# A change to a kernel

A Trainium2 kernel in Tile. Each change is traced through the code before it is run; then its result is given, and at the end why.

## The inputs

The reference program's inputs, by name, type and shape:

~~~text
x: float32 [8, 256, 512]
ctx_2048: float32 [8, 256, 512]
L0_xattn_Wq: float32 [512, 512]
L0_xattn_Wk: float32 [128, 512]
L0_xattn_Wv: float32 [128, 512]
L0_xattn_Wfc: float32 [512, 512]
L0_xattn_bfc: float32 [512]
L0_ffn_gate_weight: float32 [8, 512]
L0_ffn_gate_w: float32 [8, 352, 512]
L0_ffn_up_w: float32 [8, 352, 512]
L0_ffn_down_w: float32 [8, 512, 352]
L0_ffn_sh_gate_w: float32 [704, 512]
L0_ffn_sh_up_w: float32 [704, 512]
L0_ffn_sh_down_w: float32 [512, 704]
~~~

## The kernel

This version passes the check below. Parts that the changes do not touch are left out, as marked.

~~~python
from contextlib import ExitStack
import concourse.bass as bass
import concourse.tile as tile
from concourse import mybir
from concourse.masks import make_identity
from concourse._compat import with_exitstack
F32 = mybir.dt.float32
I32 = mybir.dt.int32
ENG = mybir.EngineType
AF = mybir.ActivationFunctionType
ALU = mybir.AluOpType
AX = mybir.AxisListType
P = 128
B, S, D = 8, 256, 512
NT = B * S
NTT = NT // P
NC = D // P
QC = S // P
H, KVH, HD = 32, 8, 16
GH = H // KVH
NG = KVH // 4
KA = HD + 1
N_EXP, F = 8, 352
FS = 704
SCH = [(5, FS - 5 * P)] + [(k, P) for k in range(5)]
FCH = [(0, 128), (128, 128), (256, 96)]
TB = 512
NTB = NT // TB
TOP_K = 2
S_R = NT + P
R = P // 2
N_FULL = 30
N_HALF = N_EXP // 2
RUN_FULL, RUN_HALF = 24, 3
N_PLAN = N_FULL + N_HALF
W = 528
W_ID = D + N_EXP
EPS = 1e-5
PSUM = bass.MemoryType.PSUM
LAG = 4
UNITS = 8
DEEP = 5
@with_exitstack
def xattn_ffn(
    ctx: ExitStack,
    tc: tile.TileContext,
    x: bass.AP,
    ctxT: bass.AP,
    wq: bass.AP,
    wkv: bass.AP,
    wfc: bass.AP,
    bfc: bass.AP,
    wgate: bass.AP,
    wsg: bass.AP,
    wsd: bass.AP,
    wgu: bass.AP,
    wd: bass.AP,
    out: bass.AP,
):
    nc = tc.nc
    ctx.enter_context(tc.manual_schedule(engines={ENG.PE, ENG.Activation, ENG.DVE, ENG.SP}))
    keep = ctx.enter_context(tc.tile_pool(name="keep", bufs=1))
    dram = ctx.enter_context(tc.tile_pool(name="dram", bufs=1, space=bass.MemoryType.DRAM))
    ps_m = ctx.enter_context(tc.tile_pool(name="ps_m", bufs=3, space=PSUM))
    right = ctx.enter_context(ExitStack())
    left = ctx.enter_context(ExitStack())
    ident = keep.tile([P, P], F32, name="ident")
    make_identity(nc, ident)
    t_exp = keep.tile([P, N_PLAN], I32, name="t_exp")
    t_row = keep.tile([P, N_PLAN], I32, name="t_row")
    t_one = keep.tile([P, N_PLAN, N_EXP], F32, name="t_one")
    t_all = keep.tile([P, 1], I32, name="t_all")
    t_end = keep.tile([P, N_EXP], I32, name="t_end")
    blank = dram.tile([R, W], F32, name="blank")
    rows = dram.tile([N_EXP * S_R + P, W], F32, name="rows")
    feed = Shared(right, tc, ps_m, wsg, wsd, out)
    tail = attention(
        left, tc, ps_m, feed, x, ctxT, wq, wkv, wfc, bfc, wgate, out, ident,
        rows, t_exp, t_row, t_one, t_all, t_end, blank,
    )
    left.close()
    routed(ctx, tc, ps_m, wgu, wd, ident, rows, t_exp, t_row, t_one, t_all, t_end, blank, out, tail, right)
class Shared:
    TOTAL = (11 + 2 * 3) * 2 * 0.88
    def __init__(self, ph, tc, ps_m, wsg, wsd, out):
        self.nc, self.ps_m, self.wsg, self.wsd, self.out = tc.nc, ps_m, wsg, wsd, out
        wp = ph.enter_context(tc.tile_pool(name="wsh", bufs=1, side="right"))
        self.sums = ph.enter_context(tc.tile_pool(name="sums", bufs=2, side="right"))
        act = ph.enter_context(tc.tile_pool(name="act", bufs=1, side="right"))
        self.work = ph.enter_context(tc.tile_pool(name="sg", bufs=2, side="right"))
        self.gu = {
            k: wp.tile([P, NC, 2 * n if n == P else P], F32, name=f"gu_w{k}") for k, n in SCH
        }
        self.down = wp.tile([P, len(SCH), D], F32, name="down")
        self.hT, self.acc = {}, {}
        self.act = act.tile([P, len(SCH), S], F32, name="act")
        self.nc.gpsimd.memset(self.act[SCH[0][1] :, SCH[0][0]], 0.0)
    def load(self):
        nc = self.nc
        for k, n in SCH:
            nc.sync.dma_start(self.gu[k], self.wsg[:, :, 2 * P * k : 2 * P * k + 2 * n])
            yield
        nc.sync.dma_start(self.down, self.wsd)
        yield
    def pieces(self, b):
        nc, ps_m = self.nc, self.ps_m
        hT = self.hT.pop(b)
        act = self.act
        for k, n in SCH:
            ps = ps_m.tile([P, 2, S], F32, tag="m", name=f"gu{b}_{k}")
# ... lines 111 to 122 left out
            sg = self.work.tile([P, S], F32, tag="sg", name=f"sg{b}_{k}")
# ... lines 124 to 128 left out
        for q in range(QC):
            ps = ps_m.tile([P, D], F32, tag="m", name=f"o{b}_{q}")
# ... lines 131 to 144 left out
class Stage:
    def __init__(self, pieces, total, start, due, *after, urgent=False):
        self.pieces, self.total, self.start, self.due = pieces, total, start, due
        self.after, self.urgent = after, urgent
        self.cost, self.over, self.open, self.rest, self.free = 0.0, False, False, 0.0, False
    def step(self):
        piece = next(self.pieces, None)
        if piece is None:
            self.over, self.open, self.free = True, False, False
            return 0.0
        cost, self.open, self.rest, *free = piece
        self.free = bool(free)
        self.cost += cost
        return cost
    def may(self):
        return all(s.over for s in self.after)
    def ready(self):
        return self.rest <= 0 and self.may()
    def ahead(self, now):
        return self.cost / self.total - (now - self.start) / (self.due - self.start)
class Gate:
    over = False
class Others:
    def __init__(self):
        self.stages, self.open, self.cuts = [], [], 0
    def add(self, *stage, **kind):
        s = Stage(*stage, **kind)
        self.stages.append(s)
        return s
    def passed(self, cost, but=None):
        for s in self.stages:
            if s is not but:
                s.rest -= cost
    def step(self, s):
        if self.open and s is not self.open[-1]:
            if s.urgent and not self.open[-1].urgent and self.cuts < 2:
                self.cuts += 1
            else:
                s = self.open[-1]
        cost = s.step()
        self.passed(cost, s)
        if s in self.open:
            self.open.remove(s)
        if s.open:
            self.open.append(s)
        if not self.open:
            self.cuts = 0
        if s.over:
            self.stages.remove(s)
        return cost
    def free(self):
        for s in self.stages[:]:
            while s.free and s.ready():
                s.step()
                if s.over:
                    self.stages.remove(s)
    def fill(self, now, least, most, warm=None):
        done = 0.0
        while done < most:
            self.free()
            some = [s for s in self.stages if s.ready()]
            if some:
                s = min(some, key=lambda s: s.ahead(now))
                if done >= least and s.ahead(now) > 0:
                    break
                done += self.step(s)
            elif warm and done < least:
                warm()
                self.passed(0.44)
                done += 0.44
            else:
                break
        self.free()
    def finish(self, s):
        while not s.over:
            self.free()
            if s.over:
                break
            some = [t for t in self.stages if t.ready()]
            if s.ready():
                self.step(s)
            elif some:
                self.step(min(some, key=lambda t: t.ahead(t.due)))
            else:
                some = [t for t in self.stages if t.may()]
                t = min(some, key=lambda t: t.rest)
                self.passed(t.rest)
                self.step(t)
class Copies:
    def __init__(self, nc):
        self.by = {"ACT": nc.scalar.copy, "DVE": nc.vector.tensor_copy}
        self.free = "ACT"
    def __call__(self, dst, src):
        self.by[self.free](dst, src)
def alone(tc, dma):
    tc.declare_no_dep(dma, group="rows", reason="no two of them write the same row")
    tc.add_to_no_dep_group("rows", dma)
def routed(ctx, tc, ps_m, wgu, wd, ident, rows, t_exp, t_row, t_one, t_all, t_end, blank, out, tail, right):
    nc = tc.nc
    weights = ctx.enter_context(tc.tile_pool(name="weights", bufs=1, reuse_waits="tile"))
    early = ctx.enter_context(tc.tile_pool(name="early", bufs=2, reuse_waits="tile"))
    ps_g = ctx.enter_context(tc.tile_pool(name="ps_g", bufs=2, space=PSUM, reuse_waits="tile"))
    ps_y = ctx.enter_context(tc.tile_pool(name="ps_y", bufs=1, space=PSUM, reuse_waits="tile"))
    wgu_all = weights.tile([P, N_EXP, NC, 2 * F], F32, name="wgu_all")
    wd_all = weights.tile([P, N_EXP, len(FCH), D], F32, name="wd_all")
    because = "worked out on the chip, at most N_EXP - 1 and N_EXP * S_R"
    def value(table, i, engine, top, p=0):
        return nc.values_load(
            table[p : p + 1, i : i + 1],
            engines=(engine,),
            min_val=0,
            max_val=top,
            skip_runtime_bounds_check_because=because,
        )
    def up_weights(e):
        nc.sync.dma_start(wgu_all[:, e], wgu[e])
    def down_weights(e):
        nc.sync.dma_start(wd_all[:, e], wd[e])
    xs, xTs, acts, aTs, exps, w1s, ids = {}, {}, {}, {}, {}, {}, {}
    def load(i):
        xs[i] = early.tile([P, W], F32, tag="xs", bufs=3, name=f"xs{i}")
        k = i - N_EXP
        step = R if k >= N_FULL else P
        for p in range(0, P, step):
            first = i * S_R if k < 0 else value(t_row, k, ENG.SP, N_EXP * S_R, p)
            nc.sync.dma_start(xs[i][p : p + step], rows[bass.ds(first, step), :])
    def second(i):
        e = value(t_exp, i - N_EXP, ENG.SP, N_EXP - 1, R)
        nc.sync.dma_start(wgu_2, wgu[bass.ds(e, 1)].rearrange("o p c f -> p (o c) f"))
        nc.sync.dma_start(wd_2, wd[bass.ds(e, 1)].rearrange("o p c d -> p (o c) d"))
    def turn(i):
        row = xs.pop(i)
        ps = ps_m.tile([P, NC, P], F32, tag="m", name=f"rx{i}")
        for c in range(NC):
            nc.tensor.transpose(ps[:, c], row[:, c * P : (c + 1) * P], ident)
        xTs[i] = early.tile([P, NC, P], F32, tag="xT", name=f"rxT{i}")
        nc.scalar.copy(xTs[i], ps)
        w1s[i] = early.tile([P, 1], F32, tag="w1", bufs=5, name=f"rw1_{i}")
        if i < N_EXP:
            nc.vector.tensor_copy(w1s[i], row[:, D + i : D + i + 1])
        else:
            wt = early.tile([P, N_EXP], F32, tag="wt", name=f"rw{i}")
            nc.vector.tensor_mul(wt, row[:, D : D + N_EXP], t_one[:, i - N_EXP])
            nc.vector.tensor_reduce(w1s[i], wt, AX.X, ALU.add)
        ids[i] = []
        for part, _ in halves(i, None, None):
            to = early.tile([P, 1], I32, tag=f"id{part.start}", bufs=6, name=f"rid{i}_{part.start}")
            to = to[: part.stop - part.start]
            nc.vector.tensor_copy(to, row[part, W_ID : W_ID + 1].bitcast(I32))
            ids[i].append(to)
    def halves(i, w, w_2):
        if i < N_EXP + N_FULL:
            return [(slice(0, P), w)]
        return [(slice(0, R), w), (slice(R, P), w_2)]
    def up(i):
        e = exps[i] = i if i < N_EXP else value(t_exp, i - N_EXP, ENG.PE, N_EXP - 1)
        gu = [ps_g.tile([P, F], F32, tag=f"g{k}", name=f"rg{i}_{k}") for k in range(2)]
        xT = xTs.pop(i)
        for k in range(2):
            for c in range(NC):
                f = slice(k * F, (k + 1) * F)
                w = wgu_all[:, bass.ds(e, 1), c, f].rearrange("p o f -> p (o f)")
                for part, w in halves(i, w, wgu_2[:, c, f]):
                    nc.tensor.matmul(
                        gu[k][part],
                        lhsT=xT[:, c, part],
                        rhs=w,
                        start=(c == 0),
                        stop=(c == NC - 1),
                    )
        sg = work.tile([P, F], F32, tag="sg", name=f"rsg{i}")
        nc.scalar.activation(sg, gu[0], AF.Silu)
        acts[i] = work.tile([P, F], F32, tag="act", name=f"ract{i}")
        nc.vector.tensor_mul(acts[i], gu[1], sg)
    def turn_act(i):
        a = acts.pop(i)
        ps = ps_m.tile([P, len(FCH), P], F32, tag="m", name=f"ra{i}")
        for fc, (f0, fn) in enumerate(FCH):
            nc.tensor.transpose(ps[:fn, fc], a[:, f0 : f0 + fn], ident)
        aT = aTs[i] = work.tile([P, len(FCH), P], F32, tag="aT", name=f"raT{i}")
        nc.vector.tensor_copy(aT[:, :2], ps[:, :2])
        nc.vector.tensor_copy(aT[: FCH[2][1], 2], ps[: FCH[2][1], 2])
    def down(i):
        e = exps.pop(i)
        o = ps_y.tile([P, D], F32, tag="y", name=f"ro{i}")
        aT = aTs.pop(i)
        for fc, (_, fn) in enumerate(FCH):
            w = wd_all[:fn, bass.ds(e, 1), fc].rearrange("p o d -> p (o d)")
            for part, w in halves(i, w, wd_2[:fn, fc]):
                nc.tensor.matmul(
                    o[part],
                    lhsT=aT[:fn, fc, part],
                    rhs=w,
                    start=(fc == 0),
                    stop=(fc == len(FCH) - 1),
                )
        y = work.tile([P, D], F32, tag="y", bufs=3, name=f"ry{i}")
        nc.vector.tensor_scalar(y, o, w1s.pop(i), None, ALU.mult)
        for to, (part, _) in zip(ids.pop(i), halves(i, None, None)):
            nc.gpsimd.indirect_dma_start(
                out=out,
                out_offset=bass.IndirectOffsetOnAxis(ap=to, axis=0),
                in_=y[part],
                in_offset=None,
                compute_op=ALU.add,
            )
    up_weights(0)
    down_weights(0)
    for i in range(3):
        load(i)
# ... lines 355 to 357 left out
    for e in range(N_EXP):
        to = value(t_end, e, ENG.SP, N_EXP * S_R)
        alone(tc, nc.sync.dma_start(rows[bass.ds(to, R), :], blank).ins)
    while tail.cost < 0.8 * tail.total:
        tail.step()
    turn(0)
    while not tail.over:
        tail.step()
    right.close()
    work = ctx.enter_context(
        tc.tile_pool(name="rwork", bufs=2, side="right", reuse_waits="tile")
    )
    others = ctx.enter_context(
        tc.tile_pool(name="others", bufs=1, side="right", reuse_waits="tile")
    )
    wgu_2 = others.tile([P, NC, 2 * F], F32, name="wgu_2")
    wd_2 = others.tile([P, len(FCH), D], F32, name="wd_2")
    def run(tiles):
        halfs = [n for n, i in enumerate(tiles) if i >= N_EXP + N_FULL]
        seconds = [0 if len(tiles) < N_EXP else N_EXP - 3, *(n + 3 for n in halfs)]
        for n, i in enumerate([*tiles, None]):
            if 3 <= n + 2 < len(tiles):
                load(tiles[n + 2])
            if i is not None and i + 3 < N_EXP:
                up_weights(i + 3)
                down_weights(i + 3)
            for k, at in zip(halfs, seconds):
                if at == n:
                    second(tiles[k])
            if n + 1 < len(tiles):
                turn(tiles[n + 1])
            if i is not None:
                up(i)
            if n > 0:
                down(tiles[n - 1])
            if i is not None:
                turn_act(i)
    full = [N_EXP + k for k in range(N_FULL)]
    half = [N_EXP + N_FULL + k for k in range(N_HALF)]
    tiles = [*range(N_EXP), *full[:RUN_FULL]]
    for k in range(RUN_HALF):
        tiles.insert(N_EXP + 4 + 7 * k, half[k])
    run(tiles)
    more = nc.values_load(
        t_all[0:1, 0:1],
# ... lines 403 to 405 left out
    )
    tiles = [*full[RUN_FULL:], *half[RUN_HALF:]]
    with tc.If(more > 1):
        for i in tiles[:3]:
            load(i)
        turn(tiles[0])
        run(tiles)
def attention(
    ph, tc, ps_m, feed, x, ctxT, wq, wkv, wfc, bfc, wgate, out, ident,
    rows, t_exp, t_row, t_one, t_all, t_end, blank,
):
    nc = tc.nc
    cp = ph.enter_context(tc.tile_pool(name="aconst", bufs=1))
    p1 = ph.enter_context(tc.tile_pool(name="p1", bufs=1))
    p2 = ph.enter_context(tc.tile_pool(name="p2", bufs=2))
    p3 = ph.enter_context(tc.tile_pool(name="p3", bufs=DEEP))
    small = ph.enter_context(tc.tile_pool(name="small", bufs=2))
    late = ph.enter_context(tc.tile_pool(name="late", bufs=1))
    ps_s = ph.enter_context(tc.tile_pool(name="ps_s", bufs=1, space=PSUM))
    ps_av = ph.enter_context(tc.tile_pool(name="ps_av", bufs=1, space=PSUM))
    nc.scalar.preload_act_table_set("exp_and_others")
    before = late.tile([P, P], F32, name="before")
    ones = late.tile([P, P], F32, name="ones")
# ... lines 429 to 438 left out
    numbers = late.tile([P, N_EXP + NTT], I32, name="numbers")
    nc.gpsimd.iota(numbers[:, :N_EXP], pattern=[[S_R, N_EXP]], base=0, channel_multiplier=0)
    nc.gpsimd.iota(numbers[:, N_EXP:], pattern=[[P, NTT]], base=0, channel_multiplier=1)
    first = late.tile([P, N_EXP], F32, name="first")
    nc.vector.tensor_copy(first, numbers[:, :N_EXP])
    ints = late.tile([P, NTT + N_PLAN], I32, name="ints")
# ... lines 445 to 455 left out
    least = late.tile([P, NTT], F32, name="least")
    n_t = late.tile([P, N_PLAN], F32, name="n_t")
    nc.gpsimd.tensor_copy(least, ints[:, :NTT])
    nc.gpsimd.tensor_copy(n_t, ints[:, NTT:])
    count = late.tile([P, N_EXP], F32, name="count")
    nc.gpsimd.memset(count, 0.0)
    empty = small.tile([P, W], F32, tag="row", bufs=4, name="empty")
# ... lines 463 to 466 left out
    mhalf = late.tile([P, QC], F32, name="mhalf")
    nc.gpsimd.memset(mhalf, -0.5)
    lower = late.tile([P, N_EXP, N_EXP], F32, name="lower")
# ... lines 470 to 480 left out
    vs = [cp.tile([P, QC, KVH, 32], F32, name=f"v{i}") for i in range(DEEP)]
    for i, t in enumerate(vs):
        (nc.gpsimd if i else nc.vector).memset(t, 1.0)
    kTs = [cp.tile([P, NG, S], F32, name=f"kT{i}") for i in range(DEEP)]
    for i, t in enumerate(kTs):
        (nc.gpsimd if i else nc.vector).memset(t, 1.0)
    def load_tiles(pool, b, key, bufs):
        tiles = []
        for q in range(QC):
            if pool:
                t = pool.tile([P, D], F32, tag=f"{key}{q}", bufs=bufs, name=f"{key}{b}_{q}")
            else:
                t = feed.down[:, q]
            nc.sync.dma_start(t, x[(b * QC + q) * P : (b * QC + q + 1) * P, :])
            tiles.append(t)
        return tiles
    def load_batch(b):
        xt = load_tiles(None if b == 1 else p2, b, "x", 1)
        cT = p2.tile([P, NC, S], F32, tag="cT", name=f"cT{b}")
        nc.sync.dma_start(cT, ctxT[b])
        return xt, cT
    loaded = {0: load_batch(0)}
    wkv_sb = cp.tile([P, NC, 2 * KVH * HD], F32, name="wkv_sb")
    nc.scalar.dma_start(wkv_sb, wkv)
    wq_sb = cp.tile([P, NC, D], F32, name="wq_sb")
    nc.sync.dma_start(wq_sb, wq)
    loaded[1] = load_batch(1)
    bfc_sb = cp.tile([P, D], F32, name="bfc_sb")
    wg_sb = cp.tile([P, NC, 32], F32, name="wg_sb")
    nc.gpsimd.memset(wg_sb, 0.0)
    chunks = cp.tile([P, N_EXP], F32, name="chunks")
# ... lines 512 to 522 left out
    wfc_sb = cp.tile([P, NC, D], F32, name="wfc_sb")
    def moments(mv, tile_, q, key):
        st = small.tile([P, 6], F32, tag="st", name=f"st{key}_{q}")
        nc.vector.bn_stats(st, tile_)
        nc.vector.bn_aggr(mv[:, q], st)
    def deviation(mv, b, key):
        rstd = small.tile([P, QC], F32, tag=f"rstd{key}", name=f"rstd{key}{b}")
        nc.vector.tensor_scalar(rstd, mv[:, :, 1], EPS, None, ALU.add)
        nc.gpsimd.tensor_tensor(rstd, rstd, mhalf, ALU.pow)
        return rstd
    def centred(dst, src, mv, rstd, q):
        nc.vector.tensor_scalar(
            dst, src, mv[:, q, 0:1], rstd[:, q : q + 1], ALU.subtract, ALU.mult
        )
    def transposed(row, dst, name):
        ps = ps_m.tile([P, NC, P], F32, tag="m", name=name)
        for c in range(NC):
            nc.tensor.transpose(ps[:, c], row[:, c * P : (c + 1) * P], ident)
        copy(dst, ps)
    copy = Copies(nc)
    qTs, os_, to_route = {}, {}, {}
    def normed(b):
        yield 0, False, 3.0 if b > 2 else 0, True
        xt, _ = loaded[b]
        mv = small.tile([P, QC, 2], F32, tag="mva", name=f"mva{b}")
        for q in range(QC):
            moments(mv, xt[q], q, f"a{b}")
        rstd = deviation(mv, b, "a")
        yield 0, False, 2.0, True
        for q in range(QC):
            centred(xt[q], xt[q], mv, rstd, q)
        yield 0, False, 0, True
    def project(b):
        xt, cT = loaded.pop(b)
        v, kT = vs[b % DEEP], kTs[b % DEEP]
        ps = ps_m.tile([P, 2 * S], F32, tag="m", name=f"pkv{b}")
        for c in range(NC):
            nc.tensor.matmul(
                ps[:, :S],
                lhsT=wkv_sb[:, c, : KVH * HD],
                rhs=cT[:, c],
                start=(c == 0),
                stop=(c == NC - 1),
            )
            if c % 2:
                yield 0.88, True, 0
        for kc in range(QC):
            for c in range(NC):
                nc.tensor.matmul(
                    ps[:, S + kc * P : S + (kc + 1) * P],
                    lhsT=cT[:, c, kc * P : (kc + 1) * P],
                    rhs=wkv_sb[:, c, KVH * HD :],
                    start=(c == 0),
                    stop=(c == NC - 1),
                )
            if kc == 0:
                yield 0.88, True, 0
        k = p1.tile([P, S], F32, tag="k", name=f"k{b}")
        copy(k, ps[:, :S])
        copy(
            v[:, :, :, :HD], ps[:, S:].rearrange("p (q g d) -> p q g d", q=QC, d=HD)
        )
        def put(G, dma):
            for r in range(4):
                g = 4 * G + r
                dma.dma_start(kT[32 * r : 32 * r + HD, G], k[g * HD : (g + 1) * HD])
        put(0, nc.sync)
        if b > 0:
            put(1, nc.sync)
        yield 0.88, False, 0
        xT = p1.tile([P, NC, S], F32, tag="xT", name=f"xT{b}")
        for q in range(QC):
            transposed(xt[q], xT[:, :, q * P : (q + 1) * P], f"tx{b}_{q}")
            yield 0.44, False, 0.8 * q
        if b == 0:
            put(1, nc.scalar)
        nxt = b + 1 if b > 0 else 2
        if nxt < B and nxt not in loaded and b != 1:
            loaded[nxt] = load_batch(nxt)
            there[nxt].over = True
        qT = qTs[b] = p3.tile([P, NG, GH, S], F32, tag="qT", name=f"qT{b}")
        q = p1.tile([P, NG, 2, S], F32, tag="q", name=f"q{b}")
        for G in range(NG):
            ps = ps_m.tile([P, 2, S], F32, tag="m", name=f"pq{b}_{G}")
            for i in range(2):
                part = slice((2 * G + i) * P, (2 * G + i + 1) * P)
                for c in range(NC):
                    nc.tensor.matmul(
                        ps[:, i],
                        lhsT=wq_sb[:, c, part],
                        rhs=xT[:, c],
                        start=(c == 0),
                        stop=(c == NC - 1),
                    )
                    if c == 1 or (c == NC - 1 and i == 0):
                        yield 0.88, True, 0
            copy(q[:, G], ps)
            done = slice(G, G + 1) if b == 0 else slice(0, NG if G == NG - 1 else 0)
            for i in range(2):
# ... lines 622 to 628 left out
    def unit(k):
        b, k = divmod(k, UNITS)
        G, k = divmod(k, UNITS // NG)
        return b, G, k // QC * 2, k % QC
    def maxima(k):
        b, G, j0, qc = unit(k)
        qT, kT = qTs[b], kTs[b % DEEP]
        ps = ps_s.tile([P, 4, 2, S], F32, tag="s", name=f"s1_{b}_{G}_{qc}_{j0}")
# ... lines 637 to 646 left out
        if qc == 0:
            nms[b, G, j0] = small.tile([P, QC, 4, 2], F32, tag="nm", bufs=3, name=f"nm{b}_{G}_{j0}")
        nc.vector.tensor_reduce(nms[b, G, j0][:, qc], ps, AX.X, ALU.max, negate=True)
    def place(k):
        b, G, j0, _ = unit(k)
        nm = nms.pop((b, G, j0))
        ps = ps_m.tile([P, S], F32, tag="m", name=f"tn{b}_{G}_{j0}")
        for qc in range(QC):
            nc.tensor.transpose(
                ps[: 2 * 4, qc * P : (qc + 1) * P], nm[:, qc].rearrange("p r j -> p (r j)"), ident
            )
        row = small.tile([2 * 4, S], F32, tag="nmT", bufs=1, name=f"nmT{b}_{G}_{j0}")
        nc.scalar.copy(row, ps[: 2 * 4])
        under = qTs[b].rearrange("(r x) g j s -> r x g j s", x=32)[:, HD, G, j0 : j0 + 2]
        nc.scalar.dma_start(under, row)
    def weights(k):
        b, G, j0, kc = unit(k)
        if k % UNITS == 0:
            os_[b] = p2.tile([P, NC, S], F32, tag="o", name=f"o{b}")
        qT, kT = qTs[b], kTs[b % DEEP]
        ps = ps_s.tile([P, 4, 2, S], F32, tag="s", name=f"s2_{b}_{G}_{kc}_{j0}")
# ... lines 668 to 676 left out
        ex = p2.tile([P, 4, 2, S], F32, tag="ex", name=f"ex{b}_{G}_{kc}_{j0}")
        nc.scalar.activation(ex, ps, AF.Exp, scale=HD**-0.5)
        return ex
    avs = {}
    def values(k, ex):
        b, G, j0, kc = unit(k)
        if kc == 0:
            avs[k] = ps_av.tile([P, 2, S], F32, tag="av", name=f"av{b}_{G}_{j0}")
# ... lines 685 to 695 left out
    def divide(b, G, j0, av):
        turned = p2.tile([P, 2, S // 32, 32], F32, tag="avt", bufs=1, name=f"avt{b}_{G}_{j0}")
# ... lines 698 to 700 left out
        rec = small.tile([P, 2, S // 32, 1], F32, tag="rec", name=f"rec{b}_{G}_{j0}")
        nc.vector.reciprocal(rec, turned[:, :, :, HD : HD + 1])
        both = p2.tile([P, S // 32, 2, HD], F32, tag="both", bufs=1, name=f"both{b}_{G}_{j0}")
# ... lines 704 to 711 left out
    def close(b):
# ... lines 713 to 717 left out
        mv = small.tile([P, QC, 2], F32, tag="mvf", name=f"mvf{b}")
        for qc in range(QC):
            ps = ps_m.tile([P, D], F32, tag="m", name=f"fc{b}_{qc}")
# ... lines 721 to 737 left out
        for qc in range(QC):
            n = small.tile([P, W], F32, tag="row", bufs=4, name=f"lnf{b}_{qc}")
# ... lines 740 to 742 left out
        hT = feed.hT[b] = feed.sums.tile([P, NC, S], F32, tag="hT", name=f"hT{b}")
# ... lines 744 to 747 left out
    def ranks(s, n, name):
        shape = [P, QC, n, n]
        mine, other = s.unsqueeze(3).to_broadcast(shape), s.unsqueeze(2).to_broadcast(shape)
        gt = small.tile(shape, F32, tag=f"gt{n}", bufs=1, name=f"gt{name}")
        nc.vector.tensor_tensor(gt, other, mine, ALU.is_gt)
        eq = small.tile(shape, F32, tag=f"eq{n}", bufs=1, name=f"eq{name}")
        nc.vector.tensor_tensor(eq, other, mine, ALU.is_equal)
        nc.vector.tensor_mul(eq, eq, lower[:, :n, :n].unsqueeze(1).to_broadcast(shape))
        nc.vector.tensor_add(gt, gt, eq)
        rank = small.tile([P, QC, n], F32, tag=f"rank{n}", bufs=2, name=f"rank{name}")
        nc.vector.tensor_reduce(rank, gt, AX.X, ALU.add)
        return rank
    def router(b, rest):
        hT, n_rows = to_route.pop(b)
        ps = ps_m.tile([P, S], F32, tag="m", name=f"lc{b}")
# ... lines 763 to 766 left out
        parts = small.tile([P, S], F32, tag="parts", bufs=1, name=f"parts{b}")
        copy(parts, ps)
        yield 0.6, False, 1.2
        ps = ps_m.tile([P, QC, N_EXP], F32, tag="m", name=f"lg{b}")
# ... lines 771 to 779 left out
        top = small.tile([P, QC, 1], F32, tag="top", name=f"top{b}")
        nc.vector.tensor_reduce(top, ps, AX.X, ALU.max)
        s = small.tile(shape, F32, tag="score", name=f"score{b}")
# ... lines 783 to 785 left out
        total = small.tile([P, QC, 1], F32, tag="total", name=f"total{b}")
# ... lines 787 to 790 left out
        best = small.tile([P, QC, 4], F32, tag="best", name=f"best{b}")
# ... lines 792 to 795 left out
        gm = small.tile([P, QC, 4], F32, tag="gm", name=f"gm{b}")
# ... lines 797 to 800 left out
        sel = small.tile(shape, F32, tag="sel", name=f"sel{b}")
# ... lines 802 to 804 left out
        pos = ps_m.tile([P, 2, QC, N_EXP], F32, tag="m", name=f"pos{b}")
# ... lines 806 to 810 left out
        place = small.tile(shape, F32, tag="place", name=f"place{b}")
# ... lines 812 to 824 left out
        for k in range(TOP_K):
            mine = small.tile(shape, F32, tag="mine", name=f"mine{b}_{k}")
            nc.vector.scalar_tensor_tensor(mine, er, float(k), place, ALU.is_equal, ALU.mult)
            at = small.tile([P, QC, 1], F32, tag="at", name=f"at{b}_{k}")
            nc.vector.tensor_reduce(at, mine, AX.X, ALU.add)
            idx = small.tile([P, QC, 1], I32, tag="idx", bufs=4, name=f"idx{b}_{k}")
# ... lines 831 to 834 left out
    def send(row, idx):
        dma = nc.gpsimd.indirect_dma_start(
            out=rows,
            out_offset=bass.IndirectOffsetOnAxis(ap=idx, axis=0),
            in_=row,
            in_offset=None,
        ).ins
        alone(tc, dma)
    def plan():
        behind = late.tile([P, N_EXP], F32, name="behind")
        nc.vector.tensor_add(behind, count, first)
        nc.vector.tensor_copy(t_end, behind)
        yield 0, False, 0, True
        def upto(n, name):
            shape = [P, N_EXP, N_EXP]
            all_ = late.tile(shape, F32, name=f"all{name}")
            nc.vector.tensor_mul(all_, lower, n.unsqueeze(1).to_broadcast(shape))
            start = late.tile([P, N_EXP], F32, name=f"start{name}")
            nc.vector.tensor_reduce(start, all_, AX.X, ALU.add)
            end = late.tile([P, N_EXP], F32, name=f"end{name}")
            nc.vector.tensor_add(end, start, n)
            return start, end
        shape = [P, N_EXP, NTT]
        more = late.tile(shape, F32, name="more")
        nc.vector.tensor_tensor(
            more,
            count.unsqueeze(2).to_broadcast(shape),
            least.unsqueeze(1).to_broadcast(shape),
            ALU.is_gt,
        )
        full = late.tile([P, N_EXP], F32, name="full")
        nc.vector.tensor_reduce(full, more, AX.X, ALU.add)
        start, end = upto(full, "f")
        yield 0, False, 0, True
        past = late.tile([P, N_EXP], F32, name="past")
        nc.vector.tensor_scalar(past, full, float(P), float(P), ALU.mult, ALU.add)
        half = late.tile([P, N_EXP], F32, name="half")
        nc.vector.tensor_tensor(half, count, past, ALU.is_gt)
        nc.vector.tensor_add(past, past, first)
        h_start, h_end = upto(half, "h")
        most = late.tile([P, 2], F32, name="most")
        nc.vector.tensor_scalar(
            most[:, 0:1], end[:, N_EXP - 1 :], 1.0 - RUN_FULL, None, ALU.add
        )
        nc.vector.tensor_scalar(
            most[:, 1:2], h_end[:, N_EXP - 1 :], 1.0 - 2 * RUN_HALF, 1.0, ALU.add, ALU.max
        )
        nc.vector.tensor_tensor(most[:, 0:1], most[:, 0:1], most[:, 1:2], ALU.max)
        nc.vector.tensor_copy(t_all, most[:, 0:1])
        yield 0, False, 0, True
        row = late.tile([P, N_PLAN], F32, name="row")
        e_t = late.tile([P, N_PLAN], F32, name="e_t")
        base = late.tile([P, N_EXP], F32, name="base")
        nc.vector.scalar_tensor_tensor(base, start, float(-P), first, ALU.mult, ALU.add)
        nc.vector.tensor_scalar(base, base, float(P), None, ALU.add)
        for name, sl, start, end, base in (
            ("f", slice(0, N_FULL), start, end, base),
            ("h", slice(N_FULL, N_PLAN), h_start, h_end, past),
        ):
            n = sl.stop - sl.start
            shape = [P, n, N_EXP]
            mine = n_t[:, sl].unsqueeze(2).to_broadcast(shape)
            here = small.tile([P, W], F32, tag="row", bufs=4, name=f"here{name}")
            here = here[:, : n * N_EXP].rearrange("p (t e) -> p t e", e=N_EXP)
            one = t_one[:, sl]
            nc.vector.tensor_tensor(here, mine, end.unsqueeze(1).to_broadcast(shape), ALU.is_ge)
            nc.vector.tensor_reduce(e_t[:, sl], here, AX.X, ALU.add)
            nc.vector.tensor_tensor(one, mine, start.unsqueeze(1).to_broadcast(shape), ALU.is_ge)
            nc.vector.tensor_sub(one, one, here)
            yield 0, False, 0, True
            nc.vector.tensor_mul(here, one, base.unsqueeze(1).to_broadcast(shape))
            nc.vector.tensor_reduce(row[:, sl], here, AX.X, ALU.add)
        nc.vector.scalar_tensor_tensor(
            row[:, :N_FULL], n_t[:, :N_FULL], float(P), row[:, :N_FULL], ALU.mult, ALU.add
        )
        no = late.tile([P, N_PLAN], F32, name="no")
        nc.vector.tensor_scalar(no, e_t, N_EXP - 0.5, None, ALU.is_gt)
        nc.vector.tensor_sub(e_t, e_t, no)
        nc.vector.tensor_copy(t_exp, e_t)
        rest = late.tile([P, N_PLAN], F32, name="rest")
        nc.vector.tensor_scalar(rest, row, -1.0, float(N_EXP * S_R), ALU.mult, ALU.add)
        nc.vector.tensor_mul(rest, rest, no)
        nc.vector.tensor_add(row, row, rest)
        nc.vector.tensor_copy(t_row, row)
        yield 0, False, 0.0
    PROJECT = 12 * 0.88 + 2 * 0.44
    CLOSE = 2 * (0.44 + 4 * 0.88)
    ROUTER = 0.6 + 0.45 + 0.45
    def warm():
        ps = ps_m.tile([P, NC, P], F32, tag="m", name="warm")
        for c in range(2):
            nc.tensor.matmul(ps[:, c], lhsT=ident, rhs=ident, start=True, stop=True)
    n = B * UNITS
    order = [("max", k) for k in range(LAG)]
    for k in range(UNITS):
        order += [("max", k + LAG)] if k + LAG < UNITS else []
        order.append(("exp", k))
    order += [("max", k + UNITS) for k in range(LAG)]
    for k in range(UNITS, n):
        order += [("max", k + LAG)] if k + LAG < n else []
        order.append(("exp", k))
    others = Others()
    for _ in range(8):
        warm()
    there = [Gate() for _ in range(B)]
    for b in range(2):
        there[b].over = True
    norms = []
    for b in range(B):
        norms.append(others.add(normed(b), 1.0, 0, 1, there[b], *norms[-1:]))
    projected = [others.add(project(0), PROJECT, 0, 1, norms[0])]
    others.finish(projected[0])
    gates = {}
    for b in range(1, B):
        start = -LAG if b < DEEP else UNITS * b - 5.5 * LAG
        projected.append(
            others.add(project(b), PROJECT, start, UNITS * b - 1.5 * LAG, projected[-1], norms[b])
        )
        if b >= DEEP:
            gates[b] = Gate()
            projected[b].after += (gates[b],)
    shared, routers, ex, now = [], [], {}, -LAG
    to_place, to_sum = [], []
    def beside():
        for k in to_sum if len(to_sum) == QC else ():
            values(k, ex.pop(k))
            others.passed(1.0)
            b, k = divmod(k, UNITS)
            if k == UNITS - 1:
                closed(b)
            if k % QC == QC - 1:
# ... lines 966 to 970 left out
    def closed(b):
# ... lines 972 to 986 left out
        shared.append(
            others.add(feed.pieces(b), feed.TOTAL, end + 6, end + 16.5, cl, *shared[-1:])
        )
    def transfers():
        nc.sync.dma_start(wfc_sb, wfc)
        yield
        nc.sync.dma_start(bfc_sb, bfc.partition_broadcast(P))
        nc.sync.dma_start(wg_sb[:, :, :N_EXP], wgate)
        yield
        yield from feed.load()
        nc.sync.dma_start(out[NT:, :], empty[:, :D])
        nc.sync.dma_start(rows[N_EXP * S_R :, :], empty)
        nc.sync.dma_start(blank, empty[:R])
        yield
        nc.sync.dma_start(
            rows[: N_EXP * S_R].rearrange("(e s) w -> s e w", s=S_R)[:P],
            empty.unsqueeze(1).to_broadcast([P, N_EXP, W]),
        )
    loads = transfers()
    others.fill(-LAG, 2.0, 2.0, warm)
    for i, (what, k) in enumerate(order):
        dull = warm if i < 44 else None
        if what == "max":
            if k % UNITS == 0:
                others.finish(projected[k // UNITS])
            copy.free = "ACT"
            maxima(k)
            others.passed(1.0)
            gap = 3.2 if len(to_sum) == QC else 2.6
            work = 1.0 * (len(to_sum) == QC) * QC
            beside()
            if k % QC == QC - 1:
                to_place.append(k)
            most = 4.6
        else:
            copy.free = "DVE"
            now = k
            ex[k] = weights(k)
# ... lines 1025 to 1033 left out
    copy.free = "ACT"
# ... lines 1035 to 1041 left out
def kernel(**inputs):
# ... lines 1043 to 1046 left out
    def chunked(w):
        return w.T.reshape(NC, P, -1).transpose(1, 0, 2)
    def up(w):
        return w.reshape(-1, F, D).transpose(0, 2, 1).reshape(-1, NC, P, F).transpose(0, 2, 1, 3)
    def down(w):
        t = np.zeros((w.shape[0], len(FCH) * P, D), w.dtype)
        t[:, :F] = w
        return t.reshape(-1, len(FCH), P, D).transpose(0, 2, 1, 3)
    def shared_up(gate, up):
        parts = []
        for k, n in sorted(SCH):
            parts += [chunked(w[k * P : k * P + n]) for w in (gate, up)]
        return np.concatenate(parts, axis=2)
    def shared_down(w):
        t = np.zeros((len(SCH) * P, D), w.dtype)
        t[:FS] = w.T
        return t.reshape(len(SCH), P, D).transpose(1, 0, 2)
# ... lines 1064 to 1084 left out
    args = [nc.dram_tensor(k, v.shape, F32, kind="ExternalInput").ap() for k, v in arrays.items()]
    args.append(nc.dram_tensor("y", (NT + P, D), F32, kind="ExternalOutput").ap())
# ... lines 1087 to 1091 left out
~~~

## The check

Each version is built for the chip and then run in the instruction-level simulator with its race detector on. The run must end, and the outputs must be finite and agree with the reference within bounds. A version can fail by a data race, a semaphore race, a deadlock, NaN or inf, wrong values, a read of memory that it has not written, or a refusal by the build. The simulator fills memory that was never written with NaN and refuses most reads of bytes that still belong to an earlier tile. Tile gives a tile its slot at its first write; tiles of one tag take their slots in the order in which the code first writes them, while other ready work may be reordered; a deadlock over slots is found when the kernel is built.

## Change 1, to the kernel above

~~~diff
--- before.py
+++ after.py
@@ -296,22 +296,25 @@
         if i < N_EXP + N_FULL:
             return [(slice(0, P), w)]
         return [(slice(0, R), w), (slice(R, P), w_2)]
+    def of_expert(i):
+        exps[i] = i if i < N_EXP else value(t_exp, i - N_EXP, ENG.PE, N_EXP - 1)
+    def product(dst, i, cols):
+        for c in range(NC):
+            w = wgu_all[:, bass.ds(exps[i], 1), c, cols].rearrange("p o f -> p (o f)")
+            for part, w in halves(i, w, wgu_2[:, c, cols]):
+                nc.tensor.matmul(
+                    dst[part],
+                    lhsT=xTs[i][:, c, part],
+                    rhs=w,
+                    start=(c == 0),
+                    stop=(c == NC - 1),
+                )
     def up(i):
-        e = exps[i] = i if i < N_EXP else value(t_exp, i - N_EXP, ENG.PE, N_EXP - 1)
+        of_expert(i)
         gu = [ps_g.tile([P, F], F32, tag=f"g{k}", name=f"rg{i}_{k}") for k in range(2)]
-        xT = xTs.pop(i)
         for k in range(2):
-            for c in range(NC):
-                f = slice(k * F, (k + 1) * F)
-                w = wgu_all[:, bass.ds(e, 1), c, f].rearrange("p o f -> p (o f)")
-                for part, w in halves(i, w, wgu_2[:, c, f]):
-                    nc.tensor.matmul(
-                        gu[k][part],
-                        lhsT=xT[:, c, part],
-                        rhs=w,
-                        start=(c == 0),
-                        stop=(c == NC - 1),
-                    )
+            product(gu[k], i, slice(k * F, (k + 1) * F))
+        del xTs[i]
         sg = work.tile([P, F], F32, tag="sg", name=f"rsg{i}")
         nc.scalar.activation(sg, gu[0], AF.Silu)
         acts[i] = work.tile([P, F], F32, tag="act", name=f"ract{i}")
@@ -324,20 +327,18 @@
         aT = aTs[i] = work.tile([P, len(FCH), P], F32, tag="aT", name=f"raT{i}")
         nc.vector.tensor_copy(aT[:, :2], ps[:, :2])
         nc.vector.tensor_copy(aT[: FCH[2][1], 2], ps[: FCH[2][1], 2])
-    def down(i):
-        e = exps.pop(i)
-        o = ps_y.tile([P, D], F32, tag="y", name=f"ro{i}")
-        aT = aTs.pop(i)
-        for fc, (_, fn) in enumerate(FCH):
-            w = wd_all[:fn, bass.ds(e, 1), fc].rearrange("p o d -> p (o d)")
-            for part, w in halves(i, w, wd_2[:fn, fc]):
-                nc.tensor.matmul(
-                    o[part],
-                    lhsT=aT[:fn, fc, part],
-                    rhs=w,
-                    start=(fc == 0),
-                    stop=(fc == len(FCH) - 1),
-                )
+    def down_chunk(o, i, fc, fn):
+        w = wd_all[:fn, bass.ds(exps[i], 1), fc].rearrange("p o d -> p (o d)")
+        for part, w in halves(i, w, wd_2[:fn, fc]):
+            nc.tensor.matmul(
+                o[part],
+                lhsT=aTs[i][:fn, fc, part],
+                rhs=w,
+                start=(fc == 0),
+                stop=(fc == len(FCH) - 1),
+            )
+    def add_up(o, i):
+        del exps[i], aTs[i]
         y = work.tile([P, D], F32, tag="y", bufs=3, name=f"ry{i}")
         nc.vector.tensor_scalar(y, o, w1s.pop(i), None, ALU.mult)
         for to, (part, _) in zip(ids.pop(i), halves(i, None, None)):
@@ -348,6 +349,42 @@
                 in_offset=None,
                 compute_op=ALU.add,
             )
+    def down(i):
+        o = ps_y.tile([P, D], F32, tag="y", name=f"ro{i}")
+        for fc, (_, fn) in enumerate(FCH):
+            down_chunk(o, i, fc, fn)
+        add_up(o, i)
+    def last(i, before):
+        of_expert(i)
+        g = ps_g.tile([P, F], F32, tag="g0", name=f"rg{i}_0")
+        product(g, i, slice(0, F))
+        sg = work.tile([P, F], F32, tag="sg", name=f"rsg{i}")
+        nc.scalar.activation(sg, g, AF.Silu)
+        down(before)
+        a = work.tile([P, F], F32, tag="act", name=f"ract{i}")
+        aTs[i] = work.tile([P, len(FCH), P], F32, tag="aT", name=f"raT{i}")
+        o = ps_y.tile([P, D], F32, tag="y", name=f"ro{i}")
+        def values_of(fc):
+            f0, fn = FCH[fc]
+            u = ps_g.tile([P, F], F32, tag=f"g{int(fc < 2)}", name=f"ru{i}_{fc}")[:, :fn]
+            product(u, i, slice(F + f0, F + f0 + fn))
+            nc.vector.tensor_mul(a[:, f0 : f0 + fn], u, sg[:, f0 : f0 + fn])
+        def turned(fc):
+            f0, fn = FCH[fc]
+            ps = ps_m.tile([P, P], F32, tag="m", name=f"ra{i}_{fc}")
+            nc.tensor.transpose(ps[:fn], a[:, f0 : f0 + fn], ident)
+            nc.vector.tensor_copy(aTs[i][:fn, fc], ps[:fn])
+        values_of(0)
+        values_of(1)
+        turned(0)
+        values_of(2)
+        turned(1)
+        down_chunk(o, i, 0, FCH[0][1])
+        turned(2)
+        for fc in (1, 2):
+            down_chunk(o, i, fc, FCH[fc][1])
+        del xTs[i]
+        add_up(o, i)
     up_weights(0)
     down_weights(0)
     for i in range(3):
@@ -375,23 +412,23 @@
     def run(tiles):
         halfs = [n for n, i in enumerate(tiles) if i >= N_EXP + N_FULL]
         seconds = [0 if len(tiles) < N_EXP else N_EXP - 3, *(n + 3 for n in halfs)]
-        for n, i in enumerate([*tiles, None]):
+        for n, i in enumerate(tiles):
             if 3 <= n + 2 < len(tiles):
                 load(tiles[n + 2])
-            if i is not None and i + 3 < N_EXP:
+            if i + 3 < N_EXP:
                 up_weights(i + 3)
                 down_weights(i + 3)
             for k, at in zip(halfs, seconds):
                 if at == n:
                     second(tiles[k])
-            if n + 1 < len(tiles):
-                turn(tiles[n + 1])
-            if i is not None:
-                up(i)
+            if n + 1 == len(tiles):
+                last(i, tiles[n - 1])
+                break
+            turn(tiles[n + 1])
+            up(i)
             if n > 0:
                 down(tiles[n - 1])
-            if i is not None:
-                turn_act(i)
+            turn_act(i)
     full = [N_EXP + k for k in range(N_FULL)]
     half = [N_EXP + N_FULL + k for k in range(N_HALF)]
     tiles = [*range(N_EXP), *full[:RUN_FULL]]
@@ -494,17 +531,20 @@
             nc.sync.dma_start(t, x[(b * QC + q) * P : (b * QC + q + 1) * P, :])
             tiles.append(t)
         return tiles
-    def load_batch(b):
-        xt = load_tiles(None if b == 1 else p2, b, "x", 1)
+    def load_rows(b):
+        return load_tiles(None if b == 1 else p2, b, "x", 1)
+    def load_context(b):
         cT = p2.tile([P, NC, S], F32, tag="cT", name=f"cT{b}")
         nc.sync.dma_start(cT, ctxT[b])
-        return xt, cT
-    loaded = {0: load_batch(0)}
+        return cT
+    contexts = {0: load_context(0)}
     wkv_sb = cp.tile([P, NC, 2 * KVH * HD], F32, name="wkv_sb")
     nc.scalar.dma_start(wkv_sb, wkv)
+    loaded = {0: load_rows(0)}
+    contexts[1] = load_context(1)
     wq_sb = cp.tile([P, NC, D], F32, name="wq_sb")
     nc.sync.dma_start(wq_sb, wq)
-    loaded[1] = load_batch(1)
+    loaded[1] = load_rows(1)
     bfc_sb = cp.tile([P, D], F32, name="bfc_sb")
     wg_sb = cp.tile([P, NC, 32], F32, name="wg_sb")
     nc.gpsimd.memset(wg_sb, 0.0)
@@ -543,7 +583,7 @@
     qTs, os_, to_route = {}, {}, {}
     def normed(b):
         yield 0, False, 3.0 if b > 2 else 0, True
-        xt, _ = loaded[b]
+        xt = loaded[b]
         mv = small.tile([P, QC, 2], F32, tag="mva", name=f"mva{b}")
         for q in range(QC):
             moments(mv, xt[q], q, f"a{b}")
@@ -552,8 +592,9 @@
         for q in range(QC):
             centred(xt[q], xt[q], mv, rstd, q)
         yield 0, False, 0, True
-    def project(b):
-        xt, cT = loaded.pop(b)
+    put = {}
+    def keys(b):
+        cT = contexts.pop(b)
         v, kT = vs[b % DEEP], kTs[b % DEEP]
         ps = ps_m.tile([P, 2 * S], F32, tag="m", name=f"pkv{b}")
         for c in range(NC):
@@ -565,7 +606,7 @@
                 stop=(c == NC - 1),
             )
             if c % 2:
-                yield 0.88, True, 0
+                yield 0.88, b != 1, 0
         for kc in range(QC):
             for c in range(NC):
                 nc.tensor.matmul(
@@ -576,29 +617,37 @@
                     stop=(c == NC - 1),
                 )
             if kc == 0:
-                yield 0.88, True, 0
-        k = p1.tile([P, S], F32, tag="k", name=f"k{b}")
+                yield 0.88, b != 1, 0
+        k = (p2 if b == 1 else p1).tile(
+            [P, S], F32, tag="both" if b == 1 else "k", bufs=1, name=f"k{b}"
+        )
         copy(k, ps[:, :S])
         copy(
             v[:, :, :, :HD], ps[:, S:].rearrange("p (q g d) -> p q g d", q=QC, d=HD)
         )
-        def put(G, dma):
+        def to_bands(G, dma):
             for r in range(4):
                 g = 4 * G + r
                 dma.dma_start(kT[32 * r : 32 * r + HD, G], k[g * HD : (g + 1) * HD])
-        put(0, nc.sync)
+        put[b] = to_bands
+        to_bands(0, nc.sync)
         if b > 0:
-            put(1, nc.sync)
+            to_bands(1, nc.sync)
         yield 0.88, False, 0
+    def project(b):
+        if b > 1:
+            yield from keys(b)
+        xt = loaded.pop(b)
         xT = p1.tile([P, NC, S], F32, tag="xT", name=f"xT{b}")
         for q in range(QC):
             transposed(xt[q], xT[:, :, q * P : (q + 1) * P], f"tx{b}_{q}")
             yield 0.44, False, 0.8 * q
         if b == 0:
-            put(1, nc.scalar)
+            put[b](1, nc.scalar)
         nxt = b + 1 if b > 0 else 2
         if nxt < B and nxt not in loaded and b != 1:
-            loaded[nxt] = load_batch(nxt)
+            contexts[nxt] = load_context(nxt)
+            loaded[nxt] = load_rows(nxt)
             there[nxt].over = True
         qT = qTs[b] = p3.tile([P, NG, GH, S], F32, tag="qT", name=f"qT{b}")
         q = p1.tile([P, NG, 2, S], F32, tag="q", name=f"q{b}")
@@ -844,7 +893,7 @@
         behind = late.tile([P, N_EXP], F32, name="behind")
         nc.vector.tensor_add(behind, count, first)
         nc.vector.tensor_copy(t_end, behind)
-        yield 0, False, 0, True
+        yield 0, False, 1.7, True
         def upto(n, name):
             shape = [P, N_EXP, N_EXP]
             all_ = late.tile(shape, F32, name=f"all{name}")
@@ -865,7 +914,7 @@
         full = late.tile([P, N_EXP], F32, name="full")
         nc.vector.tensor_reduce(full, more, AX.X, ALU.add)
         start, end = upto(full, "f")
-        yield 0, False, 0, True
+        yield 0, False, 1.7, True
         past = late.tile([P, N_EXP], F32, name="past")
         nc.vector.tensor_scalar(past, full, float(P), float(P), ALU.mult, ALU.add)
         half = late.tile([P, N_EXP], F32, name="half")
@@ -881,7 +930,7 @@
         )
         nc.vector.tensor_tensor(most[:, 0:1], most[:, 0:1], most[:, 1:2], ALU.max)
         nc.vector.tensor_copy(t_all, most[:, 0:1])
-        yield 0, False, 0, True
+        yield 0, False, 1.7, True
         row = late.tile([P, N_PLAN], F32, name="row")
         e_t = late.tile([P, N_PLAN], F32, name="e_t")
         base = late.tile([P, N_EXP], F32, name="base")
@@ -901,9 +950,10 @@
             nc.vector.tensor_reduce(e_t[:, sl], here, AX.X, ALU.add)
             nc.vector.tensor_tensor(one, mine, start.unsqueeze(1).to_broadcast(shape), ALU.is_ge)
             nc.vector.tensor_sub(one, one, here)
-            yield 0, False, 0, True
+            yield 0, False, 1.7, True
             nc.vector.tensor_mul(here, one, base.unsqueeze(1).to_broadcast(shape))
             nc.vector.tensor_reduce(row[:, sl], here, AX.X, ALU.add)
+        yield 0, False, 1.7, True
         nc.vector.scalar_tensor_tensor(
             row[:, :N_FULL], n_t[:, :N_FULL], float(P), row[:, :N_FULL], ALU.mult, ALU.add
         )
@@ -918,6 +968,7 @@
         nc.vector.tensor_copy(t_row, row)
         yield 0, False, 0.0
     PROJECT = 12 * 0.88 + 2 * 0.44
+    PROJECT_KEYS = 4 * 0.88
     CLOSE = 2 * (0.44 + 4 * 0.88)
     ROUTER = 0.6 + 0.45 + 0.45
     def warm():
@@ -934,7 +985,7 @@
         order += [("max", k + LAG)] if k + LAG < n else []
         order.append(("exp", k))
     others = Others()
-    for _ in range(8):
+    for _ in range(5):
         warm()
     there = [Gate() for _ in range(B)]
     for b in range(2):
@@ -942,13 +993,26 @@
     norms = []
     for b in range(B):
         norms.append(others.add(normed(b), 1.0, 0, 1, there[b], *norms[-1:]))
-    projected = [others.add(project(0), PROJECT, 0, 1, norms[0])]
+    others.finish(others.add(keys(0), PROJECT_KEYS, 0, 1))
+    others.finish(norms[0])
+    of_keys = others.add(keys(1), PROJECT_KEYS, 0, 1)
+    for _ in range(2):
+        others.step(of_keys)
+    projected = [others.add(project(0), PROJECT - PROJECT_KEYS, 0, 1, norms[0])]
     others.finish(projected[0])
     gates = {}
     for b in range(1, B):
         start = -LAG if b < DEEP else UNITS * b - 5.5 * LAG
         projected.append(
-            others.add(project(b), PROJECT, start, UNITS * b - 1.5 * LAG, projected[-1], norms[b])
+            others.add(
+                project(b),
+                PROJECT if b > 1 else PROJECT - PROJECT_KEYS,
+                start,
+                UNITS * b - 1.5 * LAG,
+                projected[-1],
+                norms[b],
+                of_keys,
+            )
         )
         if b >= DEEP:
             gates[b] = Gate()
@@ -997,12 +1061,11 @@
         nc.sync.dma_start(out[NT:, :], empty[:, :D])
         nc.sync.dma_start(rows[N_EXP * S_R :, :], empty)
         nc.sync.dma_start(blank, empty[:R])
-        yield
-        nc.sync.dma_start(
-            rows[: N_EXP * S_R].rearrange("(e s) w -> s e w", s=S_R)[:P],
-            empty.unsqueeze(1).to_broadcast([P, N_EXP, W]),
-        )
+        for e in range(N_EXP):
+            yield
+            nc.sync.dma_start(rows[e * S_R : e * S_R + P, :], empty)
     loads = transfers()
+    copy.free = "DVE"
     others.fill(-LAG, 2.0, 2.0, warm)
     for i, (what, k) in enumerate(order):
         dull = warm if i < 44 else None
~~~

### Trace

1. Inventory, in diff order.
- `up` is split into `of_expert`, `product` and `up`: `wgu_all`, `wgu_2`, PSUM tags g0/g1.
- `down` is split into `down_chunk`, `add_up` and `down`: PSUM tag y, `aTs`, `exps`.
- New `last(i, before)`: tags g0, g1, m, y, sg, act, aT.
- `run` loses its `None` trip and ends in `last`.
- `load_batch` becomes `load_rows` and `load_context`; the start-up DMA order changes.
- `keys(b)` leaves `project(b)`; `k1` moves to p2 tag "both"; `put` becomes a dict.
- `plan` gets rests of 1.7 and one more yield.
- Warm-ups go from 8 to 5; `of_keys` is stepped twice before `project(0)`; `copy.free = "DVE"` comes before the first fill.
- The fill of `rows` is cut into 8 DMAs.

2. `up`/`down` refactor. `product(gu[k], i, slice(k * F, (k + 1) * F))` issues the same matmuls, c outer and halves inner, start at c=0. `xTs[i]` is deleted after use and `exps[i]` is read by `down_chunk` before `add_up` deletes it. Same stream.

3. `run` trips. N_HALF = 4, so the first list has 8+24+3 = 35 entries, halves at 12, 19 and 26, and ends in a full tile. The second has 6+1 = 7 and ends in a half tile, n=6.
Trip n=0: `turn(tiles[1])`, `up`, `turn_act`. Trip n=33: `turn(tiles[34])`, `up`, `down(tiles[32])`, `turn_act(tiles[33])`. Trip n=34: `last(tiles[34], tiles[33])`. Its xT exists and so does aT of `before`. Every tile gets one `down`. For 7 tiles `seconds[0]` is 0, so `wgu_2` and `wd_2` are loaded at n=0 and used at n=6.

4. Columns in `last`. `slice(F + f0, F + f0 + fn)` gives 352..480, 480..608 and 608..704: the whole second half of 2F = 704. The gate uses 0..352. `a` is written in 0..128, 128..256 and 256..352, each before its transpose. `ps[:fn]` is [fn,128], copied into `aTs[i][:fn, fc]`; for fc=2 only 96 rows are read by `down_chunk`. No unwritten byte is read.

5. Could slots or issue order lock in `last`? PE: g, down(before), u0, u1, t0, u2, t1, d0, t2, d1, d2. DVE: y(before), mul0, mul1, copy0, mul2, copy1, copy2, y.
t0 needs mul0; copy0 needs t0; u2 needs a g0 slot, and `before`'s g0 was read by its Silu earlier. u0 and u1 take the two g1 slots, freed by the multiplications of earlier tiles. d0 needs copy0 and the single y slot, freed by y(before), first on DVE. Three m tiles have three slots. Every edge points backward in both lists.

6. PSUM flags. The Trainium skill's PSUM page says `first_mm` clears bits over the bank and written quadrants, not data. Each u piece has its own tile with one group at a time in a quadrant. In `o` the start is on fc=0 only, and the matmuls between d0 and d1 hit other banks. The half tile writes 0..63 and 64..127, different quadrants. Banks: 3 + 4 + 1 = 8, unchanged. Closed.

7. Start-up loads. cT has 2 slots: cT0, cT1, then cT2 inside `project(0)`, after `keys(0)` has read cT0. cT3 comes in `project(2)`; it needs cT1, and `project(1)` waits for `of_keys`, so cT1 has been read. x2 rows reuse the single x slots after `transposed(xt[q])` of batch 0. `normed(b)` reads `loaded[b]` as a list, and `load_rows` returns one.

8. `finish(keys(0))`: five pieces, then over. `finish(norms[0])`: first step sets free, `free()` runs the moments, rest 2.0; nothing else is ready since `norms[1]` needs `norms[0]`, so `passed` cuts the rest and `centred` runs. It ends.

9. `of_keys` steps twice: c=0,1 and c=2,3, so the K group closes, but pkv1 stays live outside `Others.open` because `b != 1` is False. Can three m slots starve? pkv1 holds one; `project(0)` needs one open product tile at a time, and each transpose tile is copied out before the second next one. Two slots suffice when slots come from a free pool. pkv1's later V matmuls set start in the same bank after K's group is complete, so K data stay.

10. k buffers. `k0` is still read by `put[b](1, nc.scalar)` in `project(0)`. Would k1 in tag "k" block on a later read? It does not use it: `tag="both" if b == 1 else "k"`, with bufs=1. Its size is 256 × 4 = 1 KiB; `both` in `divide` is 8·2·16·4 = 1 KiB. k1 is read by the `to_bands` DMAs issued right after its copies, so the slot frees before `divide`. k2 follows k0's DMAs. Each stored closure keeps its own k and kT.

11. Could `project(1)` hang? Its `after` holds `of_keys`; the fill at -LAG or `finish(projected[1])` steps it, as it has no predecessors. `after` stays a tuple, so `+= (gates[b],)` is legal. `PROJECT - PROJECT_KEYS` is only a weight. The lines in `project` that are left out decide no name visible here.

12. Copies on DVE in the fill: PSUM to SBUF, fp32, legal for VectorE.

13. x1 sits in `feed.down[:, q]`, overwritten by the ninth piece of `transfers`. `project(1)` must have been traced by then. It now has four pieces fewer, so it should end no later; the line that advances `loads` is left out.

14. `rows` fill. `rows[e * S_R : e * S_R + P, :]` for e=0..7 covers the same first 128 rows per expert. Pieces go from 11 to 18. Could a fill be traced after the first `send` and erase tokens? The cadence of `next(loads)` is left out. `max` for k=8 is at position 16, and batch 0's router comes well after that; 18 pieces at one per position would fit. Nothing printed shows the contrary. `empty` keeps its "row" slot longer, but three others remain.

15. `plan` rests: the arithmetic is unchanged; `finish` handles rests by `passed`. If the unseen tail relied on `free()` alone, `t_row` could stay unwritten; no printed line says so. The extra yield separates two DVE steps on `row`, which stays live in `late`.

16. Weighing: the `last` pipeline, the k1 slot and the scheduler gates all close. The riskiest new access is the late fill of `rows` against `send`; the disjoint 128-row fills and their trace position before batch 0's router should close it, though the cadence is unseen. Next is pkv1 held across `project(0)`, closed by the two other m slots. The forecast is that the version passes.

Verdict before the run: it passes the check (chance of passing: 80 in 100).

### Result

The version passed the check. It also gave the right result on a Trainium2 chip.

## Why change 1 passed

A near version was refused by the build:

~~~text
ValueError: Not enough space for pool "late" with 3.8125 kb per partition, max_allocated=0 in MemoryType.SB. There was 3.125 kb per partition left
  Pool allocated at kernel.py:460
  line 1149, in kernel: xattn_ffn(tc, *args)
~~~

From that version to this one:

~~~diff
--- before.py
+++ after.py
@@ -619,5 +619,7 @@
             if kc == 0:
                 yield 0.88, b != 1, 0
-        k = p1.tile([P, S], F32, tag="k", bufs=2, name=f"k{b}")
+        k = (p2 if b == 1 else p1).tile(
+            [P, S], F32, tag="both" if b == 1 else "k", bufs=1, name=f"k{b}"
+        )
         copy(k, ps[:, :S])
         copy(
~~~

The version passes, and the place with least room is SBUF space. `keys(1)` is started before `project(0)`, while `k0` is still wanted by `put[b](1, nc.scalar)`, and both versions give `k1` storage of its own; neither run shows that it must have it. The near version gave it with `tag="k", bufs=2` in `p1`. A tag's slots share one size, so that adds a slot of 256 × 4 = 1024 bytes per partition. `late` is opened after `p1`, `p2`, `p3` and `small`, and it found 3.125 KiB where it needs 3.8125: short by 0.6875 KiB, or 704 bytes. That is the refusal in the message.

The passing line puts `k1` in `p2` under `"both"`, with `bufs=1`. The tile `both` in `divide` is `[P, S // 32, 2, HD]`, 8 × 2 × 16 × 4 = 1024 bytes, the same size. So neither `p1` nor `p2` grows over the kernel before the change, and `late` has 4.125 KiB, 0.3125 (320 bytes) to spare.

The sharing is sound because `k1` is read only by the band DMAs issued just after its copies; Tile makes the first write of `both` wait for them. The rule that decides is that the slots of every open pool must fit together. The slot count comes from the code, and the limit from the message. What `k1` in a single-slot `"k"` would do is not run.

The trace in hindsight. The forecast was right. Step 10 is the one that touches the place with least room: it found `k1` in `"both"` and counted 1 KiB for each tile. It used the sizes only for slot reuse and never asked whether the pools still fit, which is what the near version failed on.

Step 8 is false: "five pieces". `keys` has four yields, at c=1, c=3, kc=0 and the end, which agrees with `4 * 0.88`.

Steps 13 and 14 rested on the left-out lines that advance `loads`, and step 15 on an unseen tail. The pass settles those doubts for the check: x1 is read before `down` is loaded, no late fill erases a sent row, and `t_row` is written. The chip run also gave the right result.

To carry over. When a change lets two tiles of one tag live at once, count the added slot in bytes against the pools opened later. If the tile instead borrows another tag, check that it is no larger than that tag's slot and that its last reader is issued before the other tile is written.
